# Vision-transformer layer: patch embedding, sigmoid attention, mixture of experts, layer normalisation

A Trainium2 kernel in raw Bass, and a series of changes to it. Each change is traced through the code, then its result is given.

The kernel embeds image patches in four chunks of 288 tokens, splitting each operand into a high and a low part that the Tensor engine multiplies in three products. It then runs sigmoid attention over tiles of 108 tokens, a first normalisation, a shared expert and the routed experts, with gathers and scatters through DRAM. A second normalisation works on 128-token tiles in three batches, whose sums lie in `acc` or in PSUM banks chosen by `sum_of`. Each of the five engines has its own program in one block, and named semaphores with counted waits are what orders them. Several buffers and PSUM banks are used in pairs, so a wait often stands for the release of a buffer two steps back.

## The inputs

The reference program's inputs, by name, type and shape:

~~~text
x: float32 [32, 3, 96, 96]
L0_tok_W: float32 [256, 768]
L0_tok_b: float32 [256]
L0_attn_bv_q: float32 [16, 16]
L0_attn_bv_k: float32 [16, 16]
L0_attn_bv_v: float32 [16, 16]
L0_ffn_gate_w: float32 [8, 256]
L0_ffn_gate_b: float32 [8]
L0_ffn_w1: float32 [8, 256, 352]
L0_ffn_b1: float32 [8, 352]
L0_ffn_w3: float32 [8, 256, 352]
L0_ffn_b3: float32 [8, 352]
L0_ffn_w2: float32 [8, 352, 256]
L0_ffn_b2: float32 [8, 256]
L0_ffn_sw1: float32 [256, 352]
L0_ffn_sb1: float32 [352]
L0_ffn_sw3: float32 [256, 352]
L0_ffn_sb3: float32 [352]
L0_ffn_sw2: float32 [352, 256]
L0_ffn_sb2: float32 [256]
~~~

## The kernel

This version passes the check below. Parts that the changes do not touch are left out, as marked.

~~~python
from contextlib import ExitStack
import concourse.bass as bass
from concourse import mybir
F32 = mybir.dt.float32
BF16 = mybir.dt.bfloat16
F32R = mybir.dt.float32r
I32 = mybir.dt.int32
ALU = mybir.AluOpType
ACT = mybir.ActivationFunctionType
AX = mybir.AxisListType
P = 128
EPS = 1e-5
MASKED = -1e30
def vit_layer(nc, patches_T, tok_wT, tok_b, bq, bk, bv_row, gate_wT, gate_b,
              w1, b1, w3, b3, w2, b2, sw1, sw3, sb13_T, sw2, sb2, out):
    K_IN, TOK = patches_T.shape
    D = tok_wT.shape[1]
    IMG = 36
    KC = K_IN // P
    C = D // P
    NH, HD = 16, 16
    HPC = P // HD
    GROUPS = P // 32
    BH = 4
    E, _, HID = w1.shape
    SH = E
    NE = E + 1
    TT = 3 * IMG
    NA = -(-TOK // TT)
    LAST = TOK - (NA - 1) * TT
    CH = 8 * IMG
    CHUNKS = [(s, min(CH, TOK - s)) for s in range(0, TOK, CH)]
    SLICES = [(0, 1), (1, KC // 2), (KC // 2, KC)]
    HALVES = [(0, KC // 2), (KC // 2, KC)]
    NT = TOK // P
    TOP = 2
    DT = 3
    R = (TOP * TOK - E) // P + E
    BATCHES = [(0, DT), (DT, NT - 3), (NT - 3, NT)]
    H2 = 2 * HID
    GRP = 3
    GT = GRP * P
    HC = [(s, min(P, HID - s)) for s in range(0, HID, P)]
    NHC = len(HC)
    h1_dram = nc.dram_tensor("h1_rows", (TOK, D), F32).ap()
    y_dram = nc.dram_tensor("y_rows", (TOP * TOK + R * P, D), F32).ap()
    with ExitStack() as ctx:
        def sb(name, shape, dt=F32):
            return ctx.enter_context(nc.sbuf_tensor(name, shape, dt))
        def sem(name):
            return ctx.enter_context(nc.semaphore(name))
        with ExitStack() as early:
            def split(name, width):
                return early.enter_context(nc.sbuf_tensor(name, [P, KC, width], F32R))
# ... lines 55 to 113 left out
        QN = C * HPC * TT
        AN = NH * TT
        VN = NH * 32
        BN = max(2 * (QN + AN + VN), E * H2 + NE * D)
# ... lines 118 to 135 left out
        def route_f(n):
            route_at[0] += n
            return gath[:, route_at[0] - n:route_at[0]]
# ... lines 139 to 179 left out
        ps_lo = ctx.enter_context(nc.psum_tensor("ps_lo", [P, 4, 512], F32))
        ps_hi = ctx.enter_context(nc.psum_tensor("ps_hi", [P, 4, 512], F32))
        slice_loaded = [sem(f"slice_loaded{i}") for i in range(len(SLICES))]
        small_loaded = sem("small_loaded")
        patch_loaded = [sem(f"patch_loaded{n}") for n in range(len(CHUNKS))]
        weights_loaded = sem("weights_loaded")
        sbias_loaded = sem("sbias_loaded")
        sb2_loaded = sem("sb2_loaded")
        rbias_loaded = sem("rbias_loaded")
        resid_loaded = sem("resid_loaded")
        pool_chain = sem("pool_chain")
        consts_ready = sem("consts_ready")
        dve_chain = sem("dve_chain")
        embed_done = sem("embed_done")
        hi_ready = sem("hi_ready")
        lo_ready = sem("lo_ready")
        pool_lo_ready = sem("pool_lo_ready")
        half_done = sem("half_done")
        hT_ready = sem("hT_ready")
        q_ready = sem("q_ready")
        scores_done = sem("scores_done")
        sig_done = sem("sig_done")
        tr_done = sem("tr_done")
        vt_cleared = sem("vt_cleared")
        v_ready = sem("v_ready")
        av_done = sem("av_done")
        zT_ready = sem("zT_ready")
        ztr_done = sem("ztr_done")
        stats_ready = sem("stats_ready")
        mv_ready = sem("mv_ready")
        vareps_ready = sem("vareps_ready")
        rstd_ready = sem("rstd_ready")
        h1_ready = sem("h1_ready")
# ... lines 213 to 254 left out
        vareps2_ready = sem("vareps2_ready")
        rstd2_ready = sem("rstd2_ready")
        nmr2_ready = sem("nmr2_ready")
        final_ready = [sem(f"final_ready{i}") for i in range(len(BATCHES))]
        out_stored = sem("out_stored")
        SF = 2 * GRP
        UNITS = NT // GRP * NHC
        UF = UNITS - 2
        def shared_place(t):
            return t if t < SF else t + R
        LOOP0 = 4
        LOOP1 = R - 1
        def split_count(n, i):
            return 2 * (i + 1) if n == 0 else 2 * len(SLICES) + 2 * (n - 1) + i + 1
        POOL_FROM = 2
        def bank_pair(i):
            return (i + 1) % 2 if i < UF else (i - UF + 1) % 2
        def y_bank(t):
            return ps_hi[:, 0 if t % 2 == 1 and t != SF - 1 else 3, 0:D]
        def routed_y_bank(r):
            return ps_hi[:, 0 if isinstance(r, int) and r == R - 1 else 3, 0:D]
        def sum_of(t):
            if t < DT:
                return acc[:, t, :]
            banks = [ps_hi[:, 2]] + [ps_lo[:, i] for i in (2, 3, 0, 1)] + [ps_hi[:, 1]]
            return banks[t - DT][:, 0:D]
        def small_inputs():
            return [(bias_d[:, :], tok_b), (qk[:, 0, :], bq), (qk[:, 1, :], bk),
                    (vrow[:, :], bv_row.partition_broadcast(P)),
                    (gwT[:, :, :], gate_wT.rearrange("(c p) e -> p c e", p=P)),
                    (gb[:, :], gate_b.partition_broadcast(P))]
        block = ctx.enter_context(nc.Block())
        @block.sync
        def _(sp):
            s, m = CHUNKS[0]
            for i, (a, b) in enumerate(SLICES):
                sp.dma_start(wT[:, a:b, :],
                             tok_wT[a * P:b * P, :].rearrange("(k p) d -> p k d", p=P)).then_inc(slice_loaded[i], 16)
                sp.dma_start(patch[:, a:b, s:s + m], patches_T[a * P:b * P, s:s + m].rearrange(
                    "(k p) t -> p k t", p=P)).then_inc(slice_loaded[i], 16)
            for n, (s, m) in list(enumerate(CHUNKS))[1:]:
                sp.dma_start(patch[:, :, s:s + m],
                             patches_T[:, s:s + m].rearrange("(k p) t -> p k t", p=P)).then_inc(patch_loaded[n], 16)
                if n == 1:
                    for dst, src in small_inputs():
                        sp.dma_start(dst, src).then_inc(small_loaded, 16)
            full_rows = (HID // P) * P
            sp.dma_start(sb13[:, :, :], sb13_T).then_inc(sbias_loaded, 16)
            for e, (a, c, d) in [(SH, (sw1, sw3, sw2))] + [(e, (w1[e], w3[e], w2[e])) for e in range(E)]:
                for i, w in enumerate((a, c)):
                    sp.dma_start(w13[:, :, e * H2 + i * HID:e * H2 + (i + 1) * HID],
                                 w.rearrange("(c p) n -> p c n", p=P)).then_inc(weights_loaded, 16)
                sp.dma_start(w2s[:, 0:HID // P, e * D:(e + 1) * D],
                             d[0:full_rows, :].rearrange("(c p) n -> p c n", p=P)).then_inc(weights_loaded, 16)
                sp.dma_start(w2s[0:HID - full_rows, NHC - 1, e * D:(e + 1) * D],
                             d[full_rows:HID, :]).then_inc(weights_loaded, 16)
            with sp.Fori(0, NA - 1) as t:
                sp.wait_ge(h1_ready, t + 1)
                sp.dma_start(h1_dram[bass.ds(t * TT, TT), :], htok[0:TT, bass.ds(t, 1), :]).then_inc(h1_stored, 16)
            sp.wait_ge(h1_ready, NA)
            sp.dma_start(h1_dram[(NA - 1) * TT:TOK, :], htok[0:LAST, NA - 1, :]).then_inc(h1_stored, 16)
            sp.wait_ge(av_done, NA)
            sp.dma_start(b2b[:, SH * D:(SH + 1) * D], sb2.partition_broadcast(P)).then_inc(sb2_loaded, 16)
            sp.wait_ge(h1_stored, 16 * NA)
            sp.wait_ge(h1tr_done, NA)
            sp.dma_start(resid[:, 0:NT, :], h1_dram.rearrange("(t p) d -> p t d", p=P)).then_inc(resid_loaded, 16)
            for i, b in enumerate((b1, b3)):
                sp.dma_start(b13[:, 0:E * H2].rearrange("p (e x) -> p e x", e=E)[:, :, i * HID:(i + 1) * HID],
                             b.partition_broadcast(P)).then_inc(rbias_loaded, 16)
            sp.dma_start(b2b[:, 0:E * D].rearrange("p (e x) -> p e x", e=E),
                         b2.partition_broadcast(P)).then_inc(rbias_loaded, 16)
            sp.wait_ge(y_stored[0], 16 * ((R + 1) // 2))
            sp.wait_ge(y_stored[1], 16 * (R // 2))
            for t in range(NT):
                sp.dma_start(yg[:, t, :, :], y_dram[TOP * t * P:TOP * (t + 1) * P, :].rearrange(
                    "(p k) d -> p k d", k=TOP)).then_inc(yg_loaded[t], 16)
            for i, (a, b) in enumerate(BATCHES):
                sp.wait_ge(final_ready[i], b - a)
                sp.dma_start(out[a * P:b * P, :].rearrange("(t p) d -> p t d", p=P),
                             acc[:, a:b, :]).then_inc(out_stored, 16)
            sp.wait_ge(out_stored, 16 * len(BATCHES))
        @block.gpsimd
        def _(pool):
            chain = [0]
            def link(ins):
                chain[0] += 1
                ins.then_inc(pool_chain, 1)
                pool.wait_ge(pool_chain, chain[0])
            nc.gpsimd.memset(half_neg[:, :], -0.5)
            nc.gpsimd.memset(eps[:, :], EPS)
# ... lines 345 to 368 left out
            def inverse_deviation(t, u, rows):
                pool.wait_ge(mv_ready, t + 1)
                nc.gpsimd.tensor_tensor(var_eps[0:rows, u, :], mv[0:rows, u, 1:2], eps[0:rows, :],
                                        ALU.add).then_inc(vareps_ready, 1)
                pool.wait_ge(vareps_ready, t + 1)
                nc.gpsimd.tensor_tensor(rstd[0:rows, u, :], var_eps[0:rows, u, :], half_neg[0:rows, :],
                                        ALU.pow).then_inc(rstd_ready, 1)
            nc.gpsimd.iota(idx[:, :], [[P, R]], base=TOP * TOK, channel_multiplier=1).then_inc(pool_chain, 1)
            pool.wait_ge(pool_chain, chain[0] + 1)
            nc.gpsimd.tensor_copy(spare[:, :], idx[:, :]).then_inc(spare_ready, 1)
            for i in range(2):
                nc.gpsimd.memset(vt[i][:, :], 0.0).then_inc(vt_cleared, 1)
            a, b = HALVES[1]
            for n, (s, m) in list(enumerate(CHUNKS))[POOL_FROM:]:
                pool.wait_ge(patch_loaded[n], 16)
                pool.wait_ge(hi_ready, split_count(n, 1))
                pool.wait_ge(embed_done, C * (n - 1))
                nc.gpsimd.tensor_tensor(patch_lo[n % 2][:, a:b, 0:m], patch[:, a:b, s:s + m],
                                        patch_hi[n % 2][:, a:b, 0:m], ALU.subtract).then_inc(pool_lo_ready, 1)
            with pool.Fori(0, NA - 2, 2) as t:
                inverse_deviation(t, 0, TT)
                inverse_deviation(t + 1, 1, TT)
            inverse_deviation(NA - 1, 0, LAST)
            pool.wait_ge(sb2_loaded, 16)
            pool.wait_ge(resid_loaded, 16)
            for g in range(NT // GRP):
                r = resid[:, g * GRP:(g + 1) * GRP, :]
                nc.gpsimd.tensor_tensor(r, r, b2b[:, SH * D:(SH + 1) * D].unsqueeze(1).broadcast_to([P, GRP, D]),
                                        ALU.add).then_inc(resid_ready, 1)
            def gather(r):
                if r >= 2:
                    pool.wait_ge(xg_loaded[r % 2], 16 * (r // 2))
                    pool.wait_ge(xtr_done, r - 1)
                nc.gpsimd.indirect_dma_start(
                    out=xg[:, r % 2, :], out_offset=None, in_=h1_dram,
                    in_offset=bass.IndirectOffsetOnAxis(ap=idx[:, r:r + 1], axis=0),
                ).then_inc(xg_loaded[r % 2], 16)
            def scatter(r):
                pool.wait_ge(y_ready, SF + r + 1)
                nc.gpsimd.indirect_dma_start(
                    out=y_dram, out_offset=bass.IndirectOffsetOnAxis(ap=dest[:, r:r + 1], axis=0),
                    in_=yb[:, r % 2, :], in_offset=None,
                ).then_inc(y_stored[r % 2], 16)
            nc.gpsimd.memset(ids[:, 0:NT, 2 * R:3 * R], 0.0)
            pool.wait_ge(in_tile_ready, 1)
            nc.gpsimd.tensor_tensor(ids[:, :, 0:R], in_tile,
                                    part_f[:, :].unsqueeze(1).broadcast_to([P, TOP * NT, R]), ALU.mult)
# ... lines 416 to 418 left out
            nc.gpsimd.tensor_copy(ids[:, NT:2 * NT, 2 * R:3 * R], in_tile[:, NT:2 * NT, :]).then_inc(ids_ready, 1)
            pool.wait_ge(h1_stored, 16 * NA)
            pool.wait_ge(idx_ready, 1)
            LAG = 5
            for r in range(R + LAG):
                if r < R:
                    gather(r)
                if r == LAG:
                    pool.wait_ge(dest_ready, 1)
                if r >= LAG:
                    scatter(r - LAG)
            for i, (a, b) in enumerate(BATCHES):
                pool.wait_ge(mv2_ready, b)
                nc.gpsimd.tensor_tensor(var_eps2[:, a:b], mv2[:, a:b, 1], eps[:, :].broadcast_to([P, b - a]),
                                        ALU.add).then_inc(vareps2_ready, 1)
                pool.wait_ge(vareps2_ready, i + 1)
                nc.gpsimd.tensor_tensor(rstd2[:, a:b], var_eps2[:, a:b], half_neg[:, :].broadcast_to([P, b - a]),
                                        ALU.pow).then_inc(rstd2_ready, 1)
                if i < len(BATCHES) - 1:
                    pool.wait_ge(rstd2_ready, i + 1)
                    nc.gpsimd.tensor_tensor(nmr2[:, a:b], mv2[:, a:b, 0], rstd2[:, a:b],
                                            ALU.mult).then_inc(nmr2_ready, 1)
                    pool.wait_ge(nmr2_ready, 2 * i + 1)
                    nc.gpsimd.tensor_tensor(nmr2[:, a:b], nmr2[:, a:b], neg_one[:, :].broadcast_to([P, b - a]),
                                            ALU.mult).then_inc(nmr2_ready, 1)
        @block.scalar
        def _(act):
            def keep_hT(n):
                s, m = CHUNKS[n]
                for c in range(C):
                    act.wait_ge(embed_done, C * n + c + 1)
                    nc.scalar.activation(hT[:, c, s:s + m], ps_hi[:, (n % 2) * C + c, 0:m], ACT.Identity,
                                         bias=bias_d[:, c:c + 1]).then_inc(hT_ready, 1)
            def sigmoid(t, u, rows):
                if not isinstance(t, int) or t >= 2:
                    act.wait_ge(av_done, t - 1)
                banks = NH // BH // C
                for c in range(C):
                    act.wait_ge(scores_done, t * C + c + 1)
                    nc.scalar.activation(
                        att[u][0:rows, c * banks:(c + 1) * banks, 0:BH * rows],
                        ps_lo[0:rows, c * banks:(c + 1) * banks, 0:BH * rows],
                        ACT.Sigmoid).then_inc(sig_done, 1)
            def keep_h1T(t, rows):
                act.wait_ge(h1tr_done, t + 1)
                nc.scalar.activation(h1T[:, :, bass.ds(t * TT, rows)],
                                     ps_hi[:, 3, 0:C * rows].rearrange("p (c t) -> p c t", c=C),
                                     ACT.Copy).then_inc(h1T_ready, 1)
            for i, (a, b) in enumerate(SLICES):
                act.wait_ge(slice_loaded[i], 32)
                nc.scalar.activation(w_hi[:, a:b, :], wT[:, a:b, :], ACT.Copy).then_inc(hi_ready, 1)
                nc.scalar.activation(patch_hi[0][:, a:b, 0:CH], patch[:, a:b, 0:CH],
                                     ACT.Copy).then_inc(hi_ready, 1)
            for n, (s, m) in list(enumerate(CHUNKS))[1:]:
                act.wait_ge(patch_loaded[n], 16)
                for i, (a, b) in enumerate(HALVES):
                    if n >= 2:
                        act.wait_ge(*((half_done, n - 1) if i == 0 else (embed_done, C * (n - 1))))
                    nc.scalar.activation(patch_hi[n % 2][:, a:b, 0:m], patch[:, a:b, s:s + m],
                                         ACT.Copy).then_inc(hi_ready, 1)
                if n == 1:
                    act.wait_ge(small_loaded, 16 * len(small_inputs()))
                keep_hT(n - 1)
            sigmoid(0, 0, TT)
            keep_hT(len(CHUNKS) - 1)
            sigmoid(1, 1, TT)
            sigmoid(2, 0, TT)
            with act.Fori(2, NA - 4, 2) as t:
                sigmoid(t + 1, 1, TT)
                keep_h1T(t - 2, TT)
# ... lines 489 to 495 left out
            def shared_up1(i):
                rows, u, m = HC[i % NHC][1], bank_pair(i), i % NHC
                act.wait_ge(sup_done, i + 1)
                if i >= 2:
                    act.wait_ge(sgated_ready, i - 1)
                if i == UF:
                    act.wait_ge(gated_ready, R)
                    act.wait_ge(hid_ready, R)
                nc.scalar.activation(sup1[0:rows, u, :], ps_lo[0:rows, 2 * u, 0:GT], ACT.Identity,
                                     bias=sb13[0:rows, 0, m:m + 1]).then_inc(sup1_ready, 1)
            def shared_silu(i):
                rows, u, g, m = HC[i % NHC][1], bank_pair(i), i // NHC, i % NHC
                act.wait_ge(sgated_ready, i + 1)
                if i == 2 * NHC:
                    act.wait_ge(mm2_done, GRP)
                nc.scalar.activation(hsT[0:rows, g % 2, m, :], sgated[0:rows, u, :],
                                     ACT.Silu).then_inc(shid_ready, 1)
            act.wait_ge(sbias_loaded, 16)
            shared_up1(0)
            keep_h1T(NA - 2, TT)
            shared_up1(1)
            keep_h1T(NA - 1, LAST)
            act.wait_ge(shifted_ready, 1)
            nc.scalar.activation(lex[:, :, :], lg[:, :, :], ACT.Exp).then_inc(exp_done, 1)
            shared_silu(0)
# ... lines 521 to 524 left out
            def keep_xT(r, u):
                act.wait_ge(xtr_done, r + 1)
                if not isinstance(r, int) or r >= 2:
                    act.wait_ge(mm1_done, r - 1)
                nc.scalar.activation(xT[:, u, :], ps_hi[:, 0, 0:C * P], ACT.Copy).then_inc(xT_ready, 1)
            def silu(r, u):
                act.wait_ge(gated_ready, r + 1)
                if not isinstance(r, int) or r >= 2:
                    act.wait_ge(htr_done, r - 1)
                nc.scalar.activation(hid[:, u, :], gated[:, u, :], ACT.Silu).then_inc(hid_ready, 1)
            def keep_hidT(r, u):
                act.wait_ge(htr_done, r + 1)
                if not isinstance(r, int) or r >= 2:
                    act.wait_ge(mm2_done, SF + r - 1)
                nc.scalar.activation(hidT[:, u, 0:NHC - 1, :], ps_hi[:, 1, 0:(NHC - 1) * P], ACT.Copy)
                rows = HC[-1][1]
                nc.scalar.activation(hidT[0:rows, u, NHC - 1, :], ps_hi[0:rows, 1, (NHC - 1) * P:NHC * P],
                                     ACT.Copy).then_inc(hidT_ready, 1)
            def step(r, u):
                if not isinstance(r, int) or r + 1 < R:
                    keep_xT(r + 1, 1 - u)
                if not isinstance(r, int) or r >= 1:
                    keep_hidT(r - 1, 1 - u)
                silu(r, u)
            def diagonals(t):
                act.wait_ge(rw_ready, 1)
                for k in range(TOP):
                    nc.scalar.activation(diag[:, t - DT, k, :], ident[:, :], ACT.Copy,
                                         scale=rw[:, k, t:t + 1]).then_inc(diag_ready, 1)
# ... lines 554 to 557 left out
            for t in range(DT + LOOP0, NT):
                diagonals(t)
            with act.Fori(LOOP0, LOOP1 - 1, 2) as r:
                step(r, 0)
                step(r + 1, 1)
            for r in range(LOOP1, R):
                step(r, r % 2)
            shared_up1(UF)
            keep_hidT(R - 1, (R - 1) % 2)
            shared_silu(UF)
            shared_up1(UF + 1)
            shared_silu(UF + 1)
            for i, (a, b) in enumerate(BATCHES[:-1]):
                act.wait_ge(nmr2_ready, 2 * (i + 1))
                for t in range(a, b):
                    nc.scalar.activation(acc[:, t, :], sum_of(t), ACT.Identity, scale=rstd2[:, t:t + 1],
                                         bias=nmr2[:, t:t + 1]).then_inc(final_ready[i], 1)
        @block.vector
        def _(dve):
            chain = [0]
            def link(ins):
                chain[0] += 1
                ins.then_inc(dve_chain, 1)
                dve.wait_ge(dve_chain, chain[0])
            v = nc.vector
            def keep_rest(rest, x, hi, done):
                dve.wait_ge(hi_ready, done)
                v.tensor_tensor(rest, x, hi, ALU.subtract).then_inc(lo_ready, 1)
            def rest_of_chunk(n):
                s, m = CHUNKS[n]
                dve.wait_ge(patch_loaded[n], 16)
                for i, (a, b) in enumerate(HALVES if n < POOL_FROM else HALVES[:1]):
                    if n >= 2:
                        dve.wait_ge(half_done, n - 1)
                    keep_rest(patch_lo[n % 2][:, a:b, 0:m], patch[:, a:b, s:s + m], patch_hi[n % 2][:, a:b, 0:m],
                              split_count(n, i))
            for i, (a, b) in enumerate(SLICES):
                dve.wait_ge(slice_loaded[i], 32)
                keep_rest(w_lo[:, a:b, :], wT[:, a:b, :], w_hi[:, a:b, :], 2 * i + 1)
                keep_rest(patch_lo[0][:, a:b, 0:CH], patch[:, a:b, 0:CH], patch_hi[0][:, a:b, 0:CH], 2 * i + 2)
            rest_of_chunk(1)
            dve.wait_ge(consts_ready, 1)
            link(v.tensor_scalar(head_i[:, :], part[:, :], 4, None, ALU.arith_shift_right))
            link(v.tensor_copy(head_f[:, :], head_i[:, :]))
            v.tensor_scalar(own_head[:, :], iota_f[:, 0:HPC], head_f[:, :], None, ALU.is_equal)
            v.tensor_scalar(full[:, :], iota_f[:, 0:NT], float(P), None, ALU.mult)
            dve.wait_ge(small_loaded, 16 * len(small_inputs()))
            for i in range(2):
                v.tensor_scalar(sgn[:, i, :], qk[:, i, :], 0.0, None, ALU.is_gt)
# ... lines 607 to 612 left out
            for c in range(C):
                last = v.tensor_scalar(sel_qk[:, c, :], own_head[:, :], sgn_qk[:, c:c + 1], None, ALU.mult)
            link(last)
            def queries(t, u, rows):
                for c in range(C):
                    if not isinstance(t, int) or t >= 2:
                        dve.wait_ge(scores_done, t * C - (C - c) - 1)
                    v.tensor_tensor(qx[u][:, c, :, 0:rows],
                                    hT[:, bass.ds(c, 1), bass.ds(t * TT, rows)].broadcast_to([P, HPC, rows]),
                                    sel_qk[:, c, :].unsqueeze(2).broadcast_to([P, HPC, rows]),
                                    ALU.mult).then_inc(q_ready, 1)
            def values(t, u, rows):
                if isinstance(t, int) and t == 0:
                    dve.wait_ge(vt_cleared, 2)
                dve.wait_ge(tr_done, t + 1)
                if not isinstance(t, int) or t >= 2:
                    dve.wait_ge(av_done, t - 1)
                heads = vt[u][0:rows, :].rearrange("p (h x) -> p h x", x=64)
                for j in range(2):
                    last = v.tensor_tensor(heads[:, :, 48 * j:48 * j + HD],
                                           ps_hi[0:rows, 2, 0:D].rearrange("p (h j x) -> p h j x", j=2, x=HD)[:, :, j, :],
                                           sgn_v[0:rows, :].rearrange("p (h j x) -> p h j x", j=2, x=HD)[:, :, j, :],
                                           ALU.mult)
                last.then_inc(v_ready, 1)
            def residual(t, u, rows):
                dve.wait_ge(av_done, t + 1)
                if not isinstance(t, int) or t >= 2:
                    dve.wait_ge(ztr_done, t - 1)
                v.tensor_tensor(zT[:, u, 0:C * rows].rearrange("p (c t) -> p c t", c=C),
                                ps_hi[:, 0, 0:C * rows].rearrange("p (c t) -> p c t", c=C),
                                hT[:, :, bass.ds(t * TT, rows)], ALU.add).then_inc(zT_ready, 1)
            def moments(t, u, rows):
                dve.wait_ge(ztr_done, t + 1)
                v.bn_stats(stats[0:rows, u, :], ps_hi[0:rows, 1, 0:D]).then_inc(stats_ready, 1)
                dve.wait_ge(consts_ready, 1)
                dve.wait_ge(stats_ready, t + 1)
                v.bn_aggr(mv[0:rows, u, :], stats[0:rows, u, :]).then_inc(mv_ready, 1)
            def normalise(t, u, rows):
                dve.wait_ge(rstd_ready, t + 1)
                v.tensor_scalar(htok[0:rows, bass.ds(t, 1), :], ps_hi[0:rows, 1, 0:D],
                                mv[0:rows, u, 0:1], rstd[0:rows, u, :], ALU.subtract,
                                ALU.mult).then_inc(h1_ready, 1)
            def tile(t, u, rows, next_rows, after_rows=TT):
                if after_rows:
                    queries(t + 2, u, after_rows)
                if next_rows:
                    values(t + 1, 1 - u, next_rows)
                if not isinstance(t, int) or t >= 1:
                    moments(t - 1, 1 - u, TT)
                residual(t, u, rows)
                if not isinstance(t, int) or t >= 1:
                    normalise(t - 1, 1 - u, TT)
            rest_of_chunk(2)
            dve.wait_ge(hT_ready, C)
            queries(0, 0, TT)
            rest_of_chunk(3)
            queries(1, 1, TT)
            dve.wait_ge(hT_ready, C * len(CHUNKS))
            values(0, 0, TT)
            tile(0, 0, TT, TT)
            with dve.Fori(1, NA - 5, 2) as t:
                tile(t, 1, TT, TT)
# ... lines 675 to 680 left out
            def softmax():
# ... lines 682 to 684 left out
                v.tensor_tensor(lg[:, :, :], lgp, lmax[:, :].unsqueeze(2).broadcast_to([P, NT, E]),
                                ALU.subtract).then_inc(shifted_ready, 1)
                dve.wait_ge(exp_done, 1)
                link(v.tensor_reduce(lsum[:, :], lex[:, :, :], AX.X, ALU.add))
# ... lines 689 to 693 left out
            def compare():
                other = biased[:, :, :].unsqueeze(2).broadcast_to([P, NT, E, E])
                own = biased[:, :, :].unsqueeze(3).broadcast_to([P, NT, E, E])
                v.tensor_tensor(pair_a[:, :, :, :], other, own, ALU.is_gt)
                link(v.tensor_tensor(pair_b[:, :, :, :], other, own, ALU.is_equal))
# ... lines 699 to 710 left out
            def gate(r, u):
# ... lines 712 to 715 left out
                for i, (dst, done) in enumerate(((up1, up1_ready), (up3, up3_ready))):
                    v.tensor_tensor(dst, ps_lo[:, u * 2 + i, 0:HID], b13[:, bass.ds(e * H2 + i * HID, HID)],
                                    ALU.add).then_inc(done, 1)
                dve.wait_ge(up1_ready, r + 1)
                dve.wait_ge(up3_ready, r + 1)
                if isinstance(r, int) and r == 0:
                    dve.wait_ge(shid_ready, UF)
                if not isinstance(r, int) or r >= 2:
                    dve.wait_ge(hid_ready, r - 1)
                v.tensor_tensor(gated[:, u, :], up1, up3, ALU.mult).then_inc(gated_ready, 1)
            def keep_y(r, u):
                dve.wait_ge(mm2_done, SF + r + 1)
                e = dve.value_load(eid[0:1, bass.ds(r, 1)], min_val=0, max_val=E - 1)
                if not isinstance(r, int) or r >= 2:
                    dve.wait_ge(y_stored[u], r // 2 * 16 if isinstance(r, int) else (r - u) * 8)
                v.tensor_tensor(yb[:, u, :], routed_y_bank(r), b2b[:, bass.ds(e * D, D)],
                                ALU.add).then_inc(y_ready, 1)
            def shared_gate(i):
# ... lines 734 to 740 left out
                v.scalar_tensor_tensor(out=sgated[0:rows, u, :], in0=ps_lo[0:rows, 2 * u + 1, 0:GT],
                                       scalar=sb13[0:rows, 1, m:m + 1], in1=sup1[0:rows, u, :],
                                       op0=ALU.add, op1=ALU.mult).then_inc(sgated_ready, 1)
            def keep_shared(t):
                dve.wait_ge(mm2_done, shared_place(t) + 1)
                dve.wait_ge(resid_ready, t // GRP + 1)
                v.tensor_tensor(acc[:, t, :], y_bank(t), resid[:, t, :], ALU.add).then_inc(y_ready, 1)
            def step(r, u):
                gate(r, u)
                if not isinstance(r, int) or r >= 2:
                    keep_y(r - 2, u)
# ... lines 752 to 775 left out
            def find_experts():
                link(v.tensor_tensor(tend[:, :], tstart[:, :], ntile[:, :], ALU.add))
                link(v.tensor_tensor(cmp_e[:, :, :], iota_f[:, 0:R].unsqueeze(2).broadcast_to([P, R, E]),
                                     tend[:, :].unsqueeze(1).broadcast_to([P, R, E]), ALU.is_ge))
                link(v.tensor_reduce(eid_f[:, :], cmp_e[:, :, :], AX.X, ALU.add))
                link(v.tensor_scalar(eid_c[:, :], eid_f[:, :], float(E - 1), None, ALU.min))
                v.tensor_copy(eid[:, :], eid_c[:, :]).then_inc(eid_ready, 1)
            def positions(k):
                last = v.tensor_tensor(at_pos[:, k * NT:(k + 1) * NT, :],
                                       iota_b[:, :].unsqueeze(1).broadcast_to([P, NT, P]),
                                       lo_b[:, k * NT:(k + 1) * NT].unsqueeze(2).broadcast_to([P, NT, P]),
                                       ALU.is_equal)
                if k == TOP - 1:
                    last.then_inc(at_pos_ready, 1)
            def find_tokens():
                dve.wait_ge(index_done, 1)
                link(v.tensor_copy(idx_f[:, :], ps_hi[:, 2, 0:4 * R]))
                link(v.scalar_tensor_tensor(out=idx_f[:, 0:R], in0=idx_f[:, R:2 * R], scalar=float(P),
                                            in1=idx_f[:, 0:R], op0=ALU.mult, op1=ALU.add))
                dve.wait_ge(spare_ready, 1)
                v.tensor_copy(idx[:, :], idx_f[:, 0:R]).then_inc(idx_ready, 1)
# ... lines 797 to 844 left out
            def combine(t):
                dve.wait_ge(yg_loaded[t], 16)
                dve.wait_ge(y_ready, shared_place(t) + 1)
                for k, done in enumerate((mix0_ready, mix_ready)):
                    v.scalar_tensor_tensor(out=acc[:, t, :], in0=yg[:, t, k, :], scalar=rw[:, k, t:t + 1],
                                           in1=acc[:, t, :], op0=ALU.mult, op1=ALU.add).then_inc(done, 1)
                    dve.wait_ge(done, t + 1)
            def moments2(t):
                if t >= DT:
                    dve.wait_ge(sum_done, t - DT + 1)
                v.bn_stats(stats2[:, t, :], sum_of(t)).then_inc(stats2_ready, 1)
                dve.wait_ge(stats2_ready, t + 1)
                v.bn_aggr(mv2[:, t, :], stats2[:, t, :]).then_inc(mv2_ready, 1)
            def finish(i):
                dve.wait_ge(rstd2_ready, i + 1)
                for t in range(*BATCHES[i]):
                    v.tensor_scalar(acc[:, t, :], sum_of(t), mv2[:, t, 0:1], rstd2[:, t:t + 1],
                                    ALU.subtract, ALU.mult).then_inc(final_ready[i], 1)
            for t in range(DT):
                combine(t)
                moments2(t)
                if t == 0:
                    keep_shared(NT - 1)
            for t in range(DT, NT):
                moments2(t)
            finish(len(BATCHES) - 1)
        @block.tensor
        def _(pe):
            mm = nc.tensor.matmul
            def embed(n):
                s, m = CHUNKS[n]
                if n >= 2:
                    pe.wait_ge(hT_ready, C * (n - 1))
                for i, (a, b) in enumerate(SLICES if n == 0 else HALVES):
                    pe.wait_ge(hi_ready, split_count(n, i))
                    if n >= POOL_FROM and i == 1:
                        pe.wait_ge(pool_lo_ready, n - POOL_FROM + 1)
                    else:
                        pe.wait_ge(lo_ready, split_count(n, i) - max(0, n - POOL_FROM))
                    for c in range(C):
                        for k in range(a, b):
                            ws = [w[:, k, c * P:(c + 1) * P] for w in (w_hi, w_lo)]
                            ps = [x[n % 2][:, k, 0:m] for x in (patch_hi, patch_lo)]
                            for j, (x, y) in enumerate(((1, 0), (0, 0), (0, 1))):
                                last = mm(ps_hi[:, (n % 2) * C + c, 0:m], ws[x], ps[y],
                                          start=(k == 0 and j == 0), stop=(k == KC - 1 and j == 2))
                        if b == KC:
                            last.then_inc(embed_done, 1)
                        elif b == KC // 2 and c == C - 1:
                            last.then_inc(half_done, 1)
            def scores(t, rows):
                for b in range(NH // BH):
                    c, h = b * BH // HPC, b * BH % HPC
                    if h == 0:
                        pe.wait_ge(q_ready, C * t + c + 1)
                        if t >= 1:
                            pe.wait_ge(sig_done, C * (t - 1) + c + 1)
                    bank = ps_lo[0:rows, b, 0:BH * rows].rearrange("p (h q) -> p h q", h=BH)
                    mm(bank, ident_bf[0:rows, 0:rows],
                       mask_bf[0:rows, 0:rows].unsqueeze(1).broadcast_to([rows, BH, rows]), start=True, stop=False)
                    last = mm(bank, hT[:, c, t * TT:t * TT + rows], qx[t % 2][:, c, h:h + BH, 0:rows],
                              start=False, stop=True)
                    if h + BH == HPC:
                        last.then_inc(scores_done, 1)
# ... lines 909 to 954 left out
            def x_transpose(r, u):
                if isinstance(r, int) and r == 0:
                    pe.wait_ge(y_ready, SF - 2)
                pe.wait_ge(xg_loaded[u], 16 * (r // 2 + 1) if isinstance(r, int) else (r - u + 2) * 8)
                if not isinstance(r, int) or r >= 1:
                    pe.wait_ge(xT_ready, r)
# ... lines 961 to 964 left out
            def up(r, u):
                e = pe.value_load(eid[0:1, bass.ds(r, 1)], min_val=0, max_val=E - 1)
                pe.wait_ge(xT_ready, r + 1)
                if isinstance(r, int) and r < 2:
                    pe.wait_ge(sgated_ready, UF)
                else:
                    pe.wait_ge(gated_ready, r - 1)
# ... lines 972 to 983 left out
            def down(r, u):
                e = pe.value_load(eid[0:1, bass.ds(r, 1)], min_val=0, max_val=E - 1)
                pe.wait_ge(hidT_ready, r + 1)
                if isinstance(r, int) and r == R - 1:
                    pe.wait_ge(xT_ready, R)
                else:
                    pe.wait_ge(y_ready, SF + r)
                for j, (s, m) in enumerate(HC):
                    last = mm(routed_y_bank(r), hidT[0:m, u, j, :], w2s[0:m, j, bass.ds(e * D, D)],
                              start=(j == 0), stop=(j == NHC - 1))
                last.then_inc(mm2_done, 1)
# ... lines 995 to 1002 left out
            def shared_up(i, halves=(0, 1)):
                g, m, u = i // NHC, i % NHC, bank_pair(i)
                s, rows = HC[m]
                if i < 2:
                    pe.wait_ge(sig_done, C * NA)
                elif i < UF:
                    pe.wait_ge(sgated_ready, i - 1)
                else:
                    pe.wait_ge(gated_ready, R - 1 + i - UF)
                for j in halves:
                    at = SH * H2 + j * HID + s
                    for c in range(C):
                        last = mm(ps_lo[0:rows, 2 * u + j, 0:GT], w13[:, c, at:at + rows],
                                  h1T[:, c, g * GT:(g + 1) * GT], start=(c == 0), stop=(c == C - 1))
                    if j == 1:
                        last.then_inc(sup_done, 1)
            def shared_down(t):
                g, x = t // GRP, t % GRP * P
                pe.wait_ge(shid_ready, NHC * (g + 1))
                if t == 0:
                    pe.wait_ge(h1T_ready, NA)
                elif t == 1:
                    pe.wait_ge(zT_ready, NA)
                elif t < SF - 1:
                    pe.wait_ge(y_ready, t - 1)
                elif t == SF - 1:
                    pe.wait_ge(y_ready, t)
                elif t < SF + 2:
                    pe.wait_ge(y_ready, SF + R)
                else:
                    pe.wait_ge(y_ready, t + R - 1)
                for j, (s, m) in enumerate(HC):
                    last = mm(y_bank(t), hsT[0:m, g % 2, j, x:x + P], w2s[0:m, j, SH * D:(SH + 1) * D],
                              start=(j == 0), stop=(j == NHC - 1))
                last.then_inc(mm2_done, 1)
# ... lines 1038 to 1057 left out
            scores(1, TT)
            pe.wait_ge(hT_ready, C * len(CHUNKS))
            to_tokens(0, TT)
            for t in range(NA):
# ... lines 1062 to 1112 left out
            for r in range(LOOP1, R):
                step(r, r % 2)
            def begin_sum(t):
                pe.wait_ge(y_ready, shared_place(t) + 1)
                mm(sum_of(t), ident[:, :], acc[:, t, :], start=True, stop=False)
            def end_sum(t):
                pe.wait_ge(yg_loaded[t], 16)
                for k in range(TOP):
                    last = mm(sum_of(t), diag[:, t - DT, k, :], yg[:, t, k, :], start=False, stop=(k == TOP - 1))
                last.then_inc(sum_done, 1)
            shared_up(UF)
            hid_transpose(R - 1, (R - 1) % 2)
            down(R - 2, (R - 2) % 2)
            pe.wait_ge(diag_ready, TOP * (NT - DT))
            begin_sum(DT)
            down(R - 1, (R - 1) % 2)
            shared_up(UF + 1)
            for t in range(SF, NT):
                shared_down(t)
            pe.wait_ge(sgated_ready, UNITS)
            for t in range(DT + 1, NT):
                begin_sum(t)
            for t in range(DT, NT):
                end_sum(t)
_IN = ["patches_T", "tok_wT", "tok_b", "bq", "bk", "bv_row", "gate_wT", "gate_b", "w1", "b1", "w3", "b3",
       "w2", "b2", "sw1", "sw3", "sb13_T", "sw2", "sb2"]
def kernel(**inputs):
    import numpy as np
    import concourse.bacc as bacc
    from concourse.bass_utils import run_bass_kernel_spmd
    a = {n.replace("L0_", ""): np.asarray(x) for n, x in inputs.items()}
    B, C, H, W = a["x"].shape
    PS = 16
    h, w = H // PS, W // PS
    D = a["tok_W"].shape[0]
# ... lines 1148 to 1161 left out
    for n in _IN:
        x = np.ascontiguousarray(laid[n])
        arrays[f"in_{n}"] = x
        args.append(nc.dram_tensor(f"in_{n}", x.shape, mybir.dt.from_np(x.dtype), kind="ExternalInput").ap())
    out = nc.dram_tensor("out", (B * h * w, D), F32, kind="ExternalOutput").ap()
# ... lines 1167 to 1170 left out
~~~

## The check

Each version is built for the chip and then run in the instruction-level simulator with its race detector on. The run must end, and the outputs must be finite and agree with the reference within bounds. A version can fail by a data race (a PSUM bank conflict among them), a semaphore race, a deadlock, NaN or inf, wrong values, a read of memory that it has not written, or a refusal by the build. The simulator fills memory that was never written with NaN and refuses most reads of bytes that still belong to an earlier tile.

## Change 1, to the kernel above

This one passes the check and is taken as given; a later change starts from it.

~~~diff
--- before.py
+++ after.py
@@ -434,13 +434,12 @@
                 pool.wait_ge(vareps2_ready, i + 1)
                 nc.gpsimd.tensor_tensor(rstd2[:, a:b], var_eps2[:, a:b], half_neg[:, :].broadcast_to([P, b - a]),
                                         ALU.pow).then_inc(rstd2_ready, 1)
-                if i < len(BATCHES) - 1:
-                    pool.wait_ge(rstd2_ready, i + 1)
-                    nc.gpsimd.tensor_tensor(nmr2[:, a:b], mv2[:, a:b, 0], rstd2[:, a:b],
-                                            ALU.mult).then_inc(nmr2_ready, 1)
-                    pool.wait_ge(nmr2_ready, 2 * i + 1)
-                    nc.gpsimd.tensor_tensor(nmr2[:, a:b], nmr2[:, a:b], neg_one[:, :].broadcast_to([P, b - a]),
-                                            ALU.mult).then_inc(nmr2_ready, 1)
+                pool.wait_ge(rstd2_ready, i + 1)
+                nc.gpsimd.tensor_tensor(nmr2[:, a:b], mv2[:, a:b, 0], rstd2[:, a:b],
+                                        ALU.mult).then_inc(nmr2_ready, 1)
+                pool.wait_ge(nmr2_ready, 2 * i + 1)
+                nc.gpsimd.tensor_tensor(nmr2[:, a:b], nmr2[:, a:b], neg_one[:, :].broadcast_to([P, b - a]),
+                                        ALU.mult).then_inc(nmr2_ready, 1)
         @block.scalar
         def _(act):
             def keep_hT(n):
~~~

## Change 2, on top of change 1

~~~diff
--- before.py
+++ after.py
@@ -566,9 +566,9 @@
             shared_silu(UF)
             shared_up1(UF + 1)
             shared_silu(UF + 1)
-            for i, (a, b) in enumerate(BATCHES[:-1]):
+            for i, (a, b) in enumerate(BATCHES):
                 act.wait_ge(nmr2_ready, 2 * (i + 1))
-                for t in range(a, b):
+                for t in range(a, min(b, NT - 2)):
                     nc.scalar.activation(acc[:, t, :], sum_of(t), ACT.Identity, scale=rstd2[:, t:t + 1],
                                          bias=nmr2[:, t:t + 1]).then_inc(final_ready[i], 1)
         @block.vector
@@ -856,7 +856,7 @@
                 v.bn_aggr(mv2[:, t, :], stats2[:, t, :]).then_inc(mv2_ready, 1)
             def finish(i):
                 dve.wait_ge(rstd2_ready, i + 1)
-                for t in range(*BATCHES[i]):
+                for t in range(NT - 2, NT):
                     v.tensor_scalar(acc[:, t, :], sum_of(t), mv2[:, t, 0:1], rstd2[:, t:t + 1],
                                     ALU.subtract, ALU.mult).then_inc(final_ready[i], 1)
             for t in range(DT):
@@ -1126,10 +1126,13 @@
             begin_sum(DT)
             down(R - 1, (R - 1) % 2)
             shared_up(UF + 1)
+            pe.wait_ge(sgated_ready, UNITS - 1)
+            begin_sum(DT + 1)
+            begin_sum(DT + 2)
             for t in range(SF, NT):
                 shared_down(t)
             pe.wait_ge(sgated_ready, UNITS)
-            for t in range(DT + 1, NT):
+            for t in range(DT + 3, NT):
                 begin_sum(t)
             for t in range(DT, NT):
                 end_sum(t)
~~~

The change divides the last batch's normalisation at tile `NT - 2` between the Scalar engine and `finish` on the Vector engine, and issues two `begin_sum` calls before the remaining `shared_down` calls. Two things are to be checked: whether `sgated_ready` at `UNITS - 1` means the `ps_lo` banks of those sums are free, and whether the two engines together cover each `acc` tile once and bring `final_ready` to `b - a`.

`bank_pair(UF)` is 1 and `bank_pair(UF + 1)` is 0, so unit `UF` holds `ps_lo` banks 2 and 3. `sum_of(4)` and `sum_of(5)` are those two. `sgated_ready` at `UNITS - 1` counts `shared_gate(UF)`, the Vector read of bank 3. Bank 2 is read by `shared_up1(UF)`, which stands before `keep_hidT(R - 1, ...)` on the Scalar engine's strict FIFO; `down(R - 1, ...)` waited for that one's `hidT_ready` at `R`. Both banks are free. The wait closes no circle, since `shared_down(6)` already needs `shid_ready` at `UNITS`, hence `sgated_ready` at `UNITS`. Tiles 6 to 8 still start after that full count, each once.

Four chunks of 288 tokens make `NT` 9. The Scalar loop takes tiles 0–2, 3–5 and 6; `finish` takes 7 and 8. `final_ready` reaches 3, 3 and 1 + 2 = 3, equal to `b - a`. Scalar reads bank 0 of `ps_lo` for tile 6, while `finish` reads `ps_lo` bank 1 and `ps_hi` bank 1. The earlier `bn_stats` of tile 6 is over before `mv2_ready` reaches 9, which precedes `nmr2_ready` at 6.

Verdict: it passes the check.

Result: the version passed the check.

## Change 3, to the kernel above

~~~diff
--- before.py
+++ after.py
@@ -622,8 +622,6 @@
                                     sel_qk[:, c, :].unsqueeze(2).broadcast_to([P, HPC, rows]),
                                     ALU.mult).then_inc(q_ready, 1)
             def values(t, u, rows):
-                if isinstance(t, int) and t == 0:
-                    dve.wait_ge(vt_cleared, 2)
                 dve.wait_ge(tr_done, t + 1)
                 if not isinstance(t, int) or t >= 2:
                     dve.wait_ge(av_done, t - 1)
~~~

The change removes the Vector engine's wait on `vt_cleared` from `values`, leaving the Pool memsets of `vt` and their increments in place. Two things are to be checked: whether both memsets of `vt` are complete before `values` first writes into either buffer, and whether the matmuls that read `vt` after `v_ready` are ordered behind the zeros as well as the values.

Pool writes `vt[0]` and `vt[1]` whole, then subtracts for chunks 2 and 3, raising `pool_lo_ready` to 2. By the Trainium skill, GPSIMD Engine Reference, a core starts its share of an instruction after finishing its share of the previous one, and an instruction completes when all eight cores are done. So the first count already stands for both memsets. `embed(2)` and `embed(3)` wait for 1 and 2 before the matmuls that raise `embed_done`. `keep_hT(3)` waits for `embed_done` at 7 and 8 and brings `hT_ready` to 8. `dve.wait_ge(hT_ready, C * len(CHUNKS))`, 2 × 4 = 8, stands directly before `values(0, 0, TT)`. Both buffers are zeroed before the first write.

`values` fills columns 0–15 and 48–63 of every 64; columns 16–47 keep the zeros. `last.then_inc(v_ready, 1)` belongs to an instruction behind that wait for 8, so `v_ready` carries the whole chain from the memsets. The Tensor engine also runs `pe.wait_ge(hT_ready, C * len(CHUNKS))` before `for t in range(NA):`. A matmul behind `v_ready` meets zeros and values, and the unawaited `vt_cleared` stops nothing.

Verdict: it passes the check.

Result: the version passed the check.

## Change 4, on top of change 3

~~~diff
--- before.py
+++ after.py
@@ -30,8 +30,7 @@
     LAST = TOK - (NA - 1) * TT
     CH = 8 * IMG
     CHUNKS = [(s, min(CH, TOK - s)) for s in range(0, TOK, CH)]
-    SLICES = [(0, 1), (1, KC // 2), (KC // 2, KC)]
-    HALVES = [(0, KC // 2), (KC // 2, KC)]
+    SLICES = [(0, 1), (1, 3), (3, KC)]
     NT = TOK // P
     TOP = 2
     DT = 3
@@ -193,14 +192,11 @@
         embed_done = sem("embed_done")
         hi_ready = sem("hi_ready")
         lo_ready = sem("lo_ready")
-        pool_lo_ready = sem("pool_lo_ready")
-        half_done = sem("half_done")
         hT_ready = sem("hT_ready")
         q_ready = sem("q_ready")
         scores_done = sem("scores_done")
         sig_done = sem("sig_done")
         tr_done = sem("tr_done")
-        vt_cleared = sem("vt_cleared")
         v_ready = sem("v_ready")
         av_done = sem("av_done")
         zT_ready = sem("zT_ready")
@@ -264,9 +260,6 @@
             return t if t < SF else t + R
         LOOP0 = 4
         LOOP1 = R - 1
-        def split_count(n, i):
-            return 2 * (i + 1) if n == 0 else 2 * len(SLICES) + 2 * (n - 1) + i + 1
-        POOL_FROM = 2
         def bank_pair(i):
             return (i + 1) % 2 if i < UF else (i - UF + 1) % 2
         def y_bank(t):
@@ -376,15 +369,6 @@
             nc.gpsimd.iota(idx[:, :], [[P, R]], base=TOP * TOK, channel_multiplier=1).then_inc(pool_chain, 1)
             pool.wait_ge(pool_chain, chain[0] + 1)
             nc.gpsimd.tensor_copy(spare[:, :], idx[:, :]).then_inc(spare_ready, 1)
-            for i in range(2):
-                nc.gpsimd.memset(vt[i][:, :], 0.0).then_inc(vt_cleared, 1)
-            a, b = HALVES[1]
-            for n, (s, m) in list(enumerate(CHUNKS))[POOL_FROM:]:
-                pool.wait_ge(patch_loaded[n], 16)
-                pool.wait_ge(hi_ready, split_count(n, 1))
-                pool.wait_ge(embed_done, C * (n - 1))
-                nc.gpsimd.tensor_tensor(patch_lo[n % 2][:, a:b, 0:m], patch[:, a:b, s:s + m],
-                                        patch_hi[n % 2][:, a:b, 0:m], ALU.subtract).then_inc(pool_lo_ready, 1)
             with pool.Fori(0, NA - 2, 2) as t:
                 inverse_deviation(t, 0, TT)
                 inverse_deviation(t + 1, 1, TT)
@@ -471,11 +455,10 @@
                                      ACT.Copy).then_inc(hi_ready, 1)
             for n, (s, m) in list(enumerate(CHUNKS))[1:]:
                 act.wait_ge(patch_loaded[n], 16)
-                for i, (a, b) in enumerate(HALVES):
-                    if n >= 2:
-                        act.wait_ge(*((half_done, n - 1) if i == 0 else (embed_done, C * (n - 1))))
-                    nc.scalar.activation(patch_hi[n % 2][:, a:b, 0:m], patch[:, a:b, s:s + m],
-                                         ACT.Copy).then_inc(hi_ready, 1)
+                if n >= 2:
+                    act.wait_ge(embed_done, C * (n - 1))
+                nc.scalar.activation(patch_hi[n % 2][:, :, 0:m], patch[:, :, s:s + m],
+                                     ACT.Copy).then_inc(hi_ready, 1)
                 if n == 1:
                     act.wait_ge(small_loaded, 16 * len(small_inputs()))
                 keep_hT(n - 1)
@@ -586,11 +569,10 @@
             def rest_of_chunk(n):
                 s, m = CHUNKS[n]
                 dve.wait_ge(patch_loaded[n], 16)
-                for i, (a, b) in enumerate(HALVES if n < POOL_FROM else HALVES[:1]):
-                    if n >= 2:
-                        dve.wait_ge(half_done, n - 1)
-                    keep_rest(patch_lo[n % 2][:, a:b, 0:m], patch[:, a:b, s:s + m], patch_hi[n % 2][:, a:b, 0:m],
-                              split_count(n, i))
+                if n >= 2:
+                    dve.wait_ge(embed_done, C * (n - 1))
+                keep_rest(patch_lo[n % 2][:, :, 0:m], patch[:, :, s:s + m], patch_hi[n % 2][:, :, 0:m],
+                          2 * len(SLICES) + n)
             for i, (a, b) in enumerate(SLICES):
                 dve.wait_ge(slice_loaded[i], 32)
                 keep_rest(w_lo[:, a:b, :], wT[:, a:b, :], w_hi[:, a:b, :], 2 * i + 1)
@@ -873,12 +855,10 @@
                 s, m = CHUNKS[n]
                 if n >= 2:
                     pe.wait_ge(hT_ready, C * (n - 1))
-                for i, (a, b) in enumerate(SLICES if n == 0 else HALVES):
-                    pe.wait_ge(hi_ready, split_count(n, i))
-                    if n >= POOL_FROM and i == 1:
-                        pe.wait_ge(pool_lo_ready, n - POOL_FROM + 1)
-                    else:
-                        pe.wait_ge(lo_ready, split_count(n, i) - max(0, n - POOL_FROM))
+                for i, (a, b) in enumerate(SLICES if n == 0 else [(0, KC)]):
+                    done = 2 * (i + 1) if n == 0 else 2 * len(SLICES) + n
+                    pe.wait_ge(hi_ready, done)
+                    pe.wait_ge(lo_ready, done)
                     for c in range(C):
                         for k in range(a, b):
                             ws = [w[:, k, c * P:(c + 1) * P] for w in (w_hi, w_lo)]
@@ -888,8 +868,6 @@
                                           start=(k == 0 and j == 0), stop=(k == KC - 1 and j == 2))
                         if b == KC:
                             last.then_inc(embed_done, 1)
-                        elif b == KC // 2 and c == C - 1:
-                            last.then_inc(half_done, 1)
             def scores(t, rows):
                 for b in range(NH // BH):
                     c, h = b * BH // HPC, b * BH % HPC
~~~

The change embeds every chunk after the first in one piece, moves the Pool engine's share of `patch_lo` to the Vector engine, and deletes `pool_lo_ready`, `half_done`, `vt_cleared` and the `vt` memsets. Two things are to be checked: whether the new `hi_ready` and `lo_ready` thresholds match the increments issued, and whether every element of `vt` that a matmul reads has been written.

The Scalar engine raises `hi_ready` twice per slice, to 6 for chunk 0, then once per chunk: 7, 8, 9. The Vector engine raises `lo_ready` in the same steps. `embed` asks for 2, 4, 6 and then `2 * len(SLICES) + n`, again 7, 8, 9, as does `rest_of_chunk` for `hi_ready`. `embed_done` at `C * (n - 1)` means chunk n - 2, the last user of the same buffers, is finished. The thresholds match.

With `VN = NH * 32` = 512, each `vt` buffer is eight groups of 64 columns. `values` writes `48 * j:48 * j + HD`, columns 0–15 and 48–63 of each group. The deleted memsets were the only printed writers of columns 16–47. `residual` reads the attention output as eight heads of 16 channels on 128 partitions. By the Trainium skill, TensorE: Matmul & The Clock Gate, an output starts at partition 0, 32, 64 or 96, so a 16-channel head is multiplied with its full 32 columns, half of them padding. Those columns enter the matmul unwritten; on a chip, leftover bytes would be added into the neighbouring head.

Verdict: it reads memory that it has not written, or goes out of bounds.

Result: the version read memory that it had not written, or went out of bounds.

~~~text
RuntimeError: Attempt to read data for sbuf tensor scratch (id: 61) accessed memory that's partially uninitialized
~~~

## Change 5, on top of change 3

~~~diff
--- before.py
+++ after.py
@@ -30,8 +30,7 @@
     LAST = TOK - (NA - 1) * TT
     CH = 8 * IMG
     CHUNKS = [(s, min(CH, TOK - s)) for s in range(0, TOK, CH)]
-    SLICES = [(0, 1), (1, KC // 2), (KC // 2, KC)]
-    HALVES = [(0, KC // 2), (KC // 2, KC)]
+    SLICES = [(0, 1), (1, 3), (3, KC)]
     NT = TOK // P
     TOP = 2
     DT = 3
@@ -193,8 +192,6 @@
         embed_done = sem("embed_done")
         hi_ready = sem("hi_ready")
         lo_ready = sem("lo_ready")
-        pool_lo_ready = sem("pool_lo_ready")
-        half_done = sem("half_done")
         hT_ready = sem("hT_ready")
         q_ready = sem("q_ready")
         scores_done = sem("scores_done")
@@ -264,9 +261,6 @@
             return t if t < SF else t + R
         LOOP0 = 4
         LOOP1 = R - 1
-        def split_count(n, i):
-            return 2 * (i + 1) if n == 0 else 2 * len(SLICES) + 2 * (n - 1) + i + 1
-        POOL_FROM = 2
         def bank_pair(i):
             return (i + 1) % 2 if i < UF else (i - UF + 1) % 2
         def y_bank(t):
@@ -376,15 +370,6 @@
             nc.gpsimd.iota(idx[:, :], [[P, R]], base=TOP * TOK, channel_multiplier=1).then_inc(pool_chain, 1)
             pool.wait_ge(pool_chain, chain[0] + 1)
             nc.gpsimd.tensor_copy(spare[:, :], idx[:, :]).then_inc(spare_ready, 1)
-            for i in range(2):
-                nc.gpsimd.memset(vt[i][:, :], 0.0).then_inc(vt_cleared, 1)
-            a, b = HALVES[1]
-            for n, (s, m) in list(enumerate(CHUNKS))[POOL_FROM:]:
-                pool.wait_ge(patch_loaded[n], 16)
-                pool.wait_ge(hi_ready, split_count(n, 1))
-                pool.wait_ge(embed_done, C * (n - 1))
-                nc.gpsimd.tensor_tensor(patch_lo[n % 2][:, a:b, 0:m], patch[:, a:b, s:s + m],
-                                        patch_hi[n % 2][:, a:b, 0:m], ALU.subtract).then_inc(pool_lo_ready, 1)
             with pool.Fori(0, NA - 2, 2) as t:
                 inverse_deviation(t, 0, TT)
                 inverse_deviation(t + 1, 1, TT)
@@ -471,11 +456,10 @@
                                      ACT.Copy).then_inc(hi_ready, 1)
             for n, (s, m) in list(enumerate(CHUNKS))[1:]:
                 act.wait_ge(patch_loaded[n], 16)
-                for i, (a, b) in enumerate(HALVES):
-                    if n >= 2:
-                        act.wait_ge(*((half_done, n - 1) if i == 0 else (embed_done, C * (n - 1))))
-                    nc.scalar.activation(patch_hi[n % 2][:, a:b, 0:m], patch[:, a:b, s:s + m],
-                                         ACT.Copy).then_inc(hi_ready, 1)
+                if n >= 2:
+                    act.wait_ge(embed_done, C * (n - 1))
+                nc.scalar.activation(patch_hi[n % 2][:, :, 0:m], patch[:, :, s:s + m],
+                                     ACT.Copy).then_inc(hi_ready, 1)
                 if n == 1:
                     act.wait_ge(small_loaded, 16 * len(small_inputs()))
                 keep_hT(n - 1)
@@ -586,11 +570,10 @@
             def rest_of_chunk(n):
                 s, m = CHUNKS[n]
                 dve.wait_ge(patch_loaded[n], 16)
-                for i, (a, b) in enumerate(HALVES if n < POOL_FROM else HALVES[:1]):
-                    if n >= 2:
-                        dve.wait_ge(half_done, n - 1)
-                    keep_rest(patch_lo[n % 2][:, a:b, 0:m], patch[:, a:b, s:s + m], patch_hi[n % 2][:, a:b, 0:m],
-                              split_count(n, i))
+                if n >= 2:
+                    dve.wait_ge(embed_done, C * (n - 1))
+                keep_rest(patch_lo[n % 2][:, :, 0:m], patch[:, :, s:s + m], patch_hi[n % 2][:, :, 0:m],
+                          2 * len(SLICES) + n)
             for i, (a, b) in enumerate(SLICES):
                 dve.wait_ge(slice_loaded[i], 32)
                 keep_rest(w_lo[:, a:b, :], wT[:, a:b, :], w_hi[:, a:b, :], 2 * i + 1)
@@ -660,6 +643,8 @@
                 residual(t, u, rows)
                 if not isinstance(t, int) or t >= 1:
                     normalise(t - 1, 1 - u, TT)
+            for i in range(2):
+                link(v.memset(vt[i][:, :], 0.0))
             rest_of_chunk(2)
             dve.wait_ge(hT_ready, C)
             queries(0, 0, TT)
@@ -873,12 +858,10 @@
                 s, m = CHUNKS[n]
                 if n >= 2:
                     pe.wait_ge(hT_ready, C * (n - 1))
-                for i, (a, b) in enumerate(SLICES if n == 0 else HALVES):
-                    pe.wait_ge(hi_ready, split_count(n, i))
-                    if n >= POOL_FROM and i == 1:
-                        pe.wait_ge(pool_lo_ready, n - POOL_FROM + 1)
-                    else:
-                        pe.wait_ge(lo_ready, split_count(n, i) - max(0, n - POOL_FROM))
+                for i, (a, b) in enumerate(SLICES if n == 0 else [(0, KC)]):
+                    done = 2 * (i + 1) if n == 0 else 2 * len(SLICES) + n
+                    pe.wait_ge(hi_ready, done)
+                    pe.wait_ge(lo_ready, done)
                     for c in range(C):
                         for k in range(a, b):
                             ws = [w[:, k, c * P:(c + 1) * P] for w in (w_hi, w_lo)]
@@ -888,8 +871,6 @@
                                           start=(k == 0 and j == 0), stop=(k == KC - 1 and j == 2))
                         if b == KC:
                             last.then_inc(embed_done, 1)
-                        elif b == KC // 2 and c == C - 1:
-                            last.then_inc(half_done, 1)
             def scores(t, rows):
                 for b in range(NH // BH):
                     c, h = b * BH // HPC, b * BH % HPC
~~~

The change embeds every chunk after the first in one piece, moves the Pool engine's share of `patch_lo` to the Vector engine, and moves the `vt` memsets there under `link`. Two things are to be checked: whether both `vt` buffers are zeroed before `values` writes them and any matmul reads them, and whether the `hi_ready`, `lo_ready` and `embed_done` thresholds match the increments and protect `patch_hi` and `patch_lo`.

Both memsets are Vector instructions under `link`, which raises `dve_chain` and waits for that same count before the queue goes on. They cover `vt[0]` and `vt[1]` whole and stand ahead of `rest_of_chunk(2)`. `values(0, 0, TT)` and the call for tile 1 inside `tile(0, 0, TT, TT)` come later on that queue. `values` fills columns 0–15 and 48–63 of every 64 and then raises `v_ready`, so a matmul behind `v_ready` finds zeros in the rest.

The Scalar engine brings `hi_ready` to 6 over three slices, then to 7, 8, 9; the Vector engine does the same for `lo_ready`. `embed` asks for 2, 4, 6, then `2 * len(SLICES) + n`, the same 7, 8, 9. `embed_done` grows by `C` = 2 per chunk, and both writers of chunk n ≥ 2 wait for `C * (n - 1)`, so chunk n - 2, the last user of the same buffers, has been multiplied. Its matmuls had waited for `lo_ready`, so the Vector read of the old `patch_hi` is over too. `embed(n)` needs `keep_hT(n - 2)`, which precedes chunk n's conversion on the Scalar queue, so no circle forms.

Verdict: it passes the check.

Result: the version passed the check.
